# A change to a kernel

A Trainium2 kernel in raw Bass. Each change is traced through the code before it is run; then its result is given, and at the end why.

## The inputs

From the reference program:

~~~python
kernel_name = 'mk_seq_preln_d2_jaxref_r8_a6b657'
~~~

The reference program's inputs, by name, type and shape:

~~~text
L0_attn_x: float32 [32, 256, 128]
L0_attn_qkv_w: float32 [128, 384]
L0_attn_qkv_b: float32 [384]
L0_attn_proj_w: float32 [128, 128]
L0_attn_proj_b: float32 [128]
L0_ffn_Wp1: float32 [128, 128]
L0_ffn_bp1: float32 [128]
L0_ffn_Wp2: float32 [128, 8]
L0_ffn_bp2: float32 [8]
L0_ffn_W1: float32 [8, 128, 256]
L0_ffn_b1: float32 [8, 256]
L0_ffn_W2: float32 [8, 256, 128]
L0_ffn_b2: float32 [8, 128]
L0_ffn_Wo: float32 [128, 128]
L0_ffn_bo: float32 [128]
L1_attn_time_decay: float32 [128]
L1_attn_time_mix_k: float32 [128]
L1_attn_time_mix_v: float32 [128]
L1_attn_time_mix_r: float32 [128]
L1_attn_Wk: float32 [128, 128]
L1_attn_Wv: float32 [128, 128]
L1_attn_Wr: float32 [128, 128]
L1_attn_Wo: float32 [128, 128]
L1_ffn_router_ln_scale: float32 [128]
L1_ffn_router_ln_bias: float32 [128]
L1_ffn_router_w: float32 [8, 128]
L1_ffn_router_b: float32 [8]
L1_ffn_expert_ln_scale: float32 [8, 128]
L1_ffn_expert_ln_bias: float32 [8, 128]
L1_ffn_w1: float32 [8, 512, 128]
L1_ffn_b1: float32 [8, 512]
L1_ffn_w2: float32 [8, 128, 512]
L1_ffn_b2: float32 [8, 128]
~~~

## The kernel

This version passes the check below. Parts that the changes do not touch are left out, as marked.

~~~python
from contextlib import ExitStack
import concourse.bass as bass
from concourse import mybir
from concourse.alu_op_type import AluOpType as ALU
ACT = mybir.ActivationFunctionType
AX = mybir.AxisListType
F32 = mybir.dt.float32
BF16 = mybir.dt.bfloat16
I32 = mybir.dt.int32
U32 = mybir.dt.uint32
P = 128
N_BATCH, SEQ, C = 32, 256, 128
TOKENS = N_BATCH * SEQ
TPG = 4
GT = TPG * P
# ... lines 16 to 18 left out
TILES = TOKENS // P
HEADS = 16
HD = C // HEADS
# ... lines 22 to 37 left out
E_SLOTS = 256
SUB = E_SLOTS // P
CAP = TOKENS + E_SLOTS
ROW = C + 1
TOP = 2
# ... lines 43 to 49 left out
class Chip:
    def __init__(self, nc):
        self.nc = nc
        self.phase = ""
    def sb(self, ctx, name, shape, dt):
        return ctx.enter_context(self.nc.sbuf_tensor(self.phase + name, shape, dt))
    def ps(self, ctx, name, shape, dt=F32):
        return ctx.enter_context(self.nc.psum_tensor(self.phase + name, shape, dt))
    def sem(self, ctx, name):
# ... lines 59 to 64 stand in the diff
    return v.rearrange("(p a) -> p a", a=1)
def wait(eng, sem, count):
    if isinstance(count, int):
        eng.wait_ge(sem, count)
        return
    held = eng.to_reg(count)
    eng.wait_ge(sem, held)
    eng.free_register(held)
# ... lines 73 to 80 left out
def newton_rsqrt(eng, always, sem, done, y, var, tmp):
    for n in range(NEWTON):
        eng.tensor_tensor(tmp[:, 2 * n], y[:, n], y[:, n], ALU.mult).then_inc(sem, 1)
        done += 1
        wait_apart(eng, always, sem, done)
        eng.tensor_tensor(tmp[:, 2 * n + 1], tmp[:, 2 * n], var, ALU.mult).then_inc(sem, 1)
        done += 1
        wait_apart(eng, always, sem, done)
        eng.tensor_scalar(tmp[:, 2 * n], tmp[:, 2 * n + 1], -0.5, 1.5, ALU.mult, ALU.add).then_inc(sem, 1)
        done += 1
        wait_apart(eng, always, sem, done)
        eng.tensor_tensor(y[:, n + 1], y[:, n], tmp[:, 2 * n], ALU.mult).then_inc(sem, 1)
# ... lines 93 to 96 left out
def attention(nc, chip, X, ident, x_in, qkv_w, qkv_b, proj_w, proj_b):
    qscale = float(HD) ** -0.5
    with ExitStack() as ctx:
        def sb(name, shape, dt=F32):
            return chip.sb(ctx, name, shape, dt)
# ... lines 102 to 122 left out
        CD = chip.dram("shift_rows", [GROUPS, C_ROWS, HEADS, GT], BF16)
# ... lines 124 to 127 left out
        def sem(name):
            return chip.sem(ctx, "a_" + name)
# ... lines 130 to 144 left out
        def tile_cols(t):
            return slice(t * P, (t + 1) * P)
# ... lines 147 to 158 left out
        def _(sp):
            xv = x_in.rearrange("b (t p) c -> p (b t) c", p=P)
            def load_x(n):
                a, b = X_CHUNKS[n]
                sp.dma_start(X[:, a * TPG:b * TPG, :], xv[:, a * TPG:b * TPG, :]).then_inc(x_chunk[n], 16)
            load_x(0)
            for dst, src in ((Wqkv[:, :], qkv_w), (Wproj[:, :], proj_w), (vb[:, :], rows(qkv_b[2 * C:3 * C])),
                             (pb[:, :], rows(proj_b))):
                sp.dma_start(dst, src).then_inc(weights_in, 16)
            for n, dst in enumerate((qb, kb)):
                for half in range(2):
                    src = qkv_b[n * C:(n + 1) * C].rearrange("(j i d a) -> i d j a", i=2, d=HD, a=1)[half]
                    sp.dma_start(dst[half * HALF:(half + 1) * HALF, :], src, allow_slow_non_contiguous=True).then_inc(weights_in, 16)
# ... lines 172 to 194 left out
            def shift_in(g, buf):
                sp.wait_ge(ct_stored, (g + 1) * 16)
                for half in range(2):
                    src = CD[bass.ds(g, 1)].rearrange("g r (j i) t -> i (g r) j t", i=2)[half]
                    at = HALF * half + K_ROWS
                    sp.dma_start(QP[at:at + C_ROWS, buf, half], src).then_inc(shifted, 16)
# ... lines 201 to 226 left out
        def _(pool):
            nc.gpsimd.memset(V[:, :, :, :, HD:VW], 1.0).then_inc(ones_set, 1)
            def norm(g, chunk=None):
# ... lines 230 to 233 left out
                nc.gpsimd.tensor_copy(Xs[:, :, :], X[:, bass.ds(g * TPG, TPG), :]).then_inc(xs_copied, 1)
                wait_apart(pool, ones_set, xs_copied, g + 1)
                nc.gpsimd.tensor_tensor(X[:, bass.ds(g * TPG, TPG), :], Xs[:, :, :],
                                        pb[:, :].unsqueeze(1).to_broadcast([P, TPG, C]), ALU.add).then_inc(x_biased, 1)
                wait_apart(pool, ones_set, aggr, (g + 1) * TPG)
                base = g * (NEWTON_OPS + 2)
                nc.gpsimd.tensor_scalar(var[:, :], mv[:, :, 1], LN_EPS, None, ALU.add).then_inc(newton, 1)
                wait_apart(pool, ones_set, newton, base + 1)
                nc.gpsimd.tensor_scalar(ny[:, 0, :].bitcast(I32), var[:, :].bitcast(I32), -0.5, RSQRT_SEED,
                                        ALU.mult, ALU.add).then_inc(newton, 1)
                wait_apart(pool, ones_set, newton, base + 2)
                newton_rsqrt(nc.gpsimd, ones_set, newton, base + 2, ny, var[:, :], ntmp)
            def split(g):
                for n, (full, f, rem, part) in enumerate(((q_out, qf, qr, QS), (k_out, kf, kr, KS))):
                    base = g * 4 + 2 * n
                    wait_apart(pool, ones_set, full, (g + 1) * 2)
                    nc.gpsimd.tensor_tensor(rem[:, :], f[:, :], part[:, 0, :], ALU.subtract).then_inc(splits, 1)
                    wait_apart(pool, ones_set, splits, base + 1)
                    nc.gpsimd.tensor_copy(part[:, 1, :], rem[:, :]).then_inc(splits, 1)
                    wait_apart(pool, ones_set, splits, base + 2)
                    nc.gpsimd.tensor_tensor(part[:, 2, :], rem[:, :], part[:, 1, :], ALU.subtract)\
                        .then_inc(parts_ready, 1)
            def split_max(g, buf):
                wait_apart(pool, ones_set, max_out, (g + 1) * MAXU)
                wait_apart(pool, ones_set, ct_full, g)
                nc.gpsimd.tensor_scalar(CB[:, :, :], MX[:, buf, :, :], -1.0, None, ALU.mult).then_inc(shift, 1)
                wait_apart(pool, ones_set, shift, g * 4 + 1)
                nc.gpsimd.tensor_scalar(CM[:, :, 0, :], CB[:, :, :], 1.0, None, ALU.mult).then_inc(shift, 1)
                wait_apart(pool, ones_set, shift, g * 4 + 2)
                nc.gpsimd.tensor_tensor(CM[:, :, 1, :], MX[:, buf, :, :], CM[:, :, 0, :], ALU.add).then_inc(shift, 1)
# ... lines 264 to 354 left out
        def _(dve):
# ... lines 356 to 385 left out
            def heads(g, f):
# ... lines 387 to 393 left out
                for n in range(TPB):
                    nc.vector.tensor_tensor(
                        O[:, b * TPB + n, 2 * QUAD * half:2 * QUAD * (half + 1), :].rearrange("p (q c) d -> p q c d", q=2),
                        sums[:, n, :, :, 0:HD], REC[:, n, :, :].unsqueeze(3).to_broadcast([P, 2, QUAD, HD]),
                        ALU.mult).then_inc(o_out, 1)
# ... lines 399 to 447 left out
        def _(pe):
# ... lines 449 to 593 left out
                        pvt(g, 2, o_out, g * n_o + 2 * TPB)
            run(step, pe)
            g = GROUPS - 1
            pv(g, QUADS - 1, g % BUFS)
# ... lines 598 to 608 stand in the diff
        Wp1, Wp2, b1c, b2r = sb("Wp1", [C, C]), sb("Wp2", [C, EB]), sb("bp1c", [C, 1]), sb("bp2r", [P, EB])
        L, LN = sb("L", [N_BATCH, C]), sb("LN", [N_BATCH, C])
        LT, NT = sb("LT", [C, N_BATCH]), sb("NT", [C, N_BATCH])
        stat, mv, var = sb("nstat", [N_BATCH, 6]), sb("nmv", [N_BATCH, 2]), sb("nvar", [N_BATCH, 1])
        ny, ntmp = sb("nny", [N_BATCH, NEWTON + 1, 1]), sb("nntmp", [N_BATCH, 2 * NEWTON, 1])
        logits, best, index = sb("logits", [N_BATCH, EB]), sb("best", [N_BATCH, 8]), sb("index", [N_BATCH, 8], U32)
        last_rows = chip.dram("last_rows", [N_BATCH, C], F32)
        PT, PN = (chip.ps(ctx, n, [P, GT]) for n in ("npt", "npn"))
# ... lines 617 to 630 stand in the diff
            for dst, src in ((Wp1[:, :], Wp1d), (Wp2[:, :], Wp2d), (b1c[:, :], column(bp1)), (b2r[:, :], rows(bp2))):
                sp.dma_start(dst, src).then_inc(w_in, 16)
# ... lines 633 to 644 stand in the diff
        @block.vector
        def _(dve):
            dve.wait_ge(w_in, 64)
            dve.wait_ge(rows_in, 16)
# ... lines 649 to 652 left out
            nc.vector.tensor_scalar(var[:, :], mv[:, 1:2], LN_EPS, None, ALU.add).then_inc(chain, 1)
            dve.wait_ge(chain, 3)
            nc.vector.tensor_scalar(ny[:, 0, :].bitcast(I32), var[:, :].bitcast(I32), -0.5, RSQRT_SEED,
                                    ALU.mult, ALU.add).then_inc(newton, 1)
            dve.wait_ge(newton, 1)
            newton_rsqrt(nc.vector, w_in, newton, 1, ny, var[:, :], ntmp)
            nc.vector.tensor_scalar(LN[:, :], L[:, :], mv[:, 0:1], ny[:, NEWTON, 0:1], ALU.subtract, ALU.mult)\
                .then_inc(chain, 1)
            dve.wait_ge(t_full, 1)
            nc.vector.tensor_copy(LT[:, :], PT[:, 0:N_BATCH]).then_inc(t_out, 1)
            dve.wait_ge(l_full, 1)
            nc.vector.tensor_tensor(logits[:, :], PT[0:N_BATCH, 0:EB], b2r[0:N_BATCH, :], ALU.add).then_inc(chain, 1)
            dve.wait_ge(chain, 5)
# ... lines 666 to 694 stand in the diff
            pe.wait_ge(chain, 4)
            nc.tensor.transpose(PT[:, 0:N_BATCH], LN[:, :], ident[0:N_BATCH, 0:N_BATCH]).then_inc(t_full, 1)
            pe.wait_ge(t_out, 1)
# ... lines 698 to 731 stand in the diff
    NB = FT + 1
    ER = t["L1_ffn_router_w"].shape[0]
    LAST = 6
    with ExitStack() as ctx:
        def sb(name, shape, dt=F32):
            return chip.sb(ctx, name, shape, dt)
        W1e, W2e = sb("W1e", [P, 2, BPG, F]), sb("W2e", [P, 2, BPG, FT, C])
        biases, Be = sb("biases", [P, E, NB]), sb("Be", [P, 2, BPG, NB])
        brow = sb("brow", [E, NB, P])
        sel = sb("sel", [1, N_BATCH], U32)
        Wo, bo, one_row = sb("Wo", [P, C]), sb("bo", [1, C]), sb("one_row", [1, P])
# ... lines 743 to 757 left out
        revi, rev = sb("revi", [P, ER], I32), sb("rev", [P, ER])
        starti = sb("starti", [P, ER], I32)
        tri, ones = sb("tri", [P, P]), sb("ones", [P, P])
        trib, onesb = sb("trib", [P, P], BF16), sb("onesb", [P, P], BF16)
        keep = sb("keep", [P, ER, TPG + 1])
        D1, SX = sb("D1", [P, ER, TPG + 1]), sb("SX", [P, ER, TPG + 1])
        SL, slot = sb("SL", [P, TPG, ER]), sb("slot", [P, TOP, TPG])
        SI = sb("SI", [P, 2, TOP, TPG], U32)
        head, headi, start, count = sb("head", [1, ER]), sb("headi", [1, ER], U32), sb("start", [1, ER]), sb("count", [1, ER])
        padi, pad, ends, gain = sb("padi", [1, ER], I32), sb("pad", [1, ER]), sb("ends", [1, ER]), sb("gain", [1, ER])
        one, ioti, iot = sb("one", [1, ER]), sb("ioti", [1, NT], I32), sb("iot", [1, NT])
# ... lines 769 to 774 stand in the diff
        WM = sb("WM", [P, 2, 2, C])
        rest = sb("rest", [P, 2])
        TH, MM = sb("TH", [P, TPG, C]), sb("MM", [P, TPG, C])
# ... lines 778 to 780 left out
        PT, PR_, PO, PVV, PG, PQ = (chip.ps(ctx, n, [P, GT]) for n in ("bpt", "bpr", "bpo", "bpv", "bpg", "bpq"))
        PH = [chip.ps(ctx, f"bph{n}", [P, GT]) for n in range(BPG)]
        def sem(name):
            return chip.sem(ctx, "b_" + name)
# ... lines 785 to 792 left out
        (hn_added, ht_full, ht_out, h1_full, g_out, r_full, r_out, o_full, x_ffn, yt_full, yt_out, scanned,
         v_full, v_out, gate_full, gate_out, o2_full, gated, x_rwkv, zt_full, zt_out, lg_full, lg_out,
         z_copied, goals_in, chain, masked, ranks_full, placed, run_in, scattered, xa_in, xf_back, xr_back) = (sem(n) for n in (
# ... lines 796 to 802 stand in the diff
            return m[:, bass.ds(g * TPG, TPG), :]
        def tiles1(m, g):
            return m[:, bass.ds(g * TPG, TPG)]
# ... lines 806 to 818 left out
        def _(sp):
# ... lines 820 to 828 left out
            for dst, src in loads:
                sp.dma_start(dst, src).then_inc(w_in, 16)
            sp.dma_start(sel[:, :], chosen.rearrange("b a -> a b")).then_inc(sel_in, 16)
# ... lines 832 to 857 left out
            sp.wait_ge(pads_in, 16 * ER)
        @block.gpsimd
        def _(pool):
            pool.wait_ge(w_in, 16 * (N_IN - 1))
            nc.gpsimd.memset(zero[:, :], 0.0).then_inc(zero_set, 1)
            nc.gpsimd.iota(revi[:, :], pattern=[[-1, ER]], base=ER, channel_multiplier=0).then_inc(consts, 1)
            nc.gpsimd.iota(starti[:, :], pattern=[[CAP, ER]], base=0, channel_multiplier=0).then_inc(consts, 1)
# ... lines 865 to 869 left out
            nc.gpsimd.iota(ioti[:, :], pattern=[[E_SLOTS, NT]], base=0, channel_multiplier=0).then_inc(consts, 1)
# ... lines 871 to 874 left out
            nc.gpsimd.memset(empty[:, :, C:ROW].bitcast(I32), 4 * TOKENS).then_inc(pad_set, 1)
            nc.gpsimd.affine_select(out=tri[:, :], in_=tri[:, :], compare_op=ALU.is_gt, fill=0.0, base=0,
                                    pattern=[[1, P]], channel_multiplier=-1).then_inc(consts, 1)
            def rsqrts(k, r):
                norms = [n for n in range(3) if at(r, 2 * n)]
                for n in norms:
# ... lines 881 to 885 left out
                    nc.gpsimd.tensor_scalar(var[:, n * TPG:(n + 1) * TPG], mv[n][:, :, 1], slope, least,
                                            ALU.mult, ALU.add).then_inc(var_set[n], 1)
# ... lines 888 to 890 left out
                nc.gpsimd.tensor_scalar(ny[:, 0, part].bitcast(I32), var[:, part].bitcast(I32), -0.5, RSQRT_SEED,
                                        ALU.mult, ALU.add).then_inc(newton, 1)
# ... lines 893 to 895 left out
            def add_norm(g):
                wait_apart(pool, w_in, applied[0], (g + 1) * TPG)
                wait_apart(pool, w_in, xa_in, g + 1)
                nc.gpsimd.tensor_tensor(tiles(X, g), tiles(X, g), HN[:, :, :], ALU.add).then_inc(hn_added, 1)
# ... lines 900 to 923 left out
        def _(act):
# ... lines 925 to 930 left out
            nc.scalar.activation(decb[:, :], zero[:, :], ACT.Identity, bias=dec[:, 0:1]).then_inc(act_set, 1)
            def turned(g, full, out, dst, used, per):
# ... lines 933 to 935 left out
                nc.scalar.copy(dst[:, :], PT[:, :]).then_inc(out, 1)
            def ahead(g, r):
                if not (isinstance(g, int) and g < 2):
                    act.wait_ge(applied[0], (g - 1) * TPG)
                nc.scalar.copy(XA[:, r % 2], tiles(X, g)).then_inc(xa_in, 1)
            def back(g, full, src, out):
                act.wait_ge(full, g + 1)
                nc.scalar.copy(tiles(X, g), src[:, :, :]).then_inc(out, 1)
            def gelus(g, b, r):
# ... lines 945 to 948 left out
                for n in range(FT):
                    nc.scalar.activation(G[:, b, n, :], PH[b][:, n * SEQ:(n + 1) * SEQ], ACT.Gelu,
                                         bias=Be[:, r % 2, b, n:n + 1]).then_inc(g_out, 1)
            def reasoned(g, r):
# ... lines 953 to 955 left out
                for b in range(BPG):
                    nc.scalar.activation(RT[:, b * SEQ:(b + 1) * SEQ], PR_[:, b * SEQ:(b + 1) * SEQ], ACT.Identity,
                                         bias=Be[:, r % 2, b, FT:NB]).then_inc(r_out, 1)
            def values(g):
# ... lines 960 to 962 left out
                nc.scalar.copy(VT[:, :], PVV[:, :]).then_inc(v_out, 1)
# ... lines 964 to 969 left out
            def copies(g, r):
# ... lines 971 to 973 left out
                for n in range(TOP):
                    nc.scalar.copy(ZX[:, r % 2, n, :, 0:C], ZN[:, :, :]).then_inc(z_copied, 1)
            def step(k, r):
# ... lines 977 to 992 left out
                if at(r, 1):
                    reasoned(k - 1, r - 1)
                if at(r, 4):
# ... lines 996 to 1001 stand in the diff
        def _(dve):
            dve.wait_ge(w_in, 16 * (N_IN - 1))
            dve.wait_ge(pe_set, 1)
            nc.vector.tensor_copy(biases[:, :, :].rearrange("p e n -> p n e"),
                                  PT[:, 0:NB * E].rearrange("p (n e) -> p n e", n=NB)).then_inc(dve_set, 1)
            dve.wait_ge(pe_set, 2)
            nc.vector.tensor_copy(WT[:, :, :], PO[:, 0:3 * C].rearrange("p (n c) -> p n c", n=3)).then_inc(dve_set, 1)
            for n, m in enumerate((tmv, tmr)):
                nc.vector.tensor_scalar(rest[:, n:n + 1], m[:, :], -1.0, 1.0, ALU.mult, ALU.add).then_inc(mix_set, 1)
            dve.wait_ge(mix_set, 2)
            dve.wait_ge(dve_set, 2)
            for n, m in enumerate((tmv, tmr)):
                nc.vector.tensor_scalar(WM[:, n, 0, :], WT[:, n, :], m[:, 0:1], None, ALU.mult).then_inc(mix_set, 1)
                nc.vector.tensor_scalar(WM[:, n, 1, :], WT[:, n, :], rest[:, n:n + 1], None, ALU.mult).then_inc(mix_set, 1)
# ... lines 1016 to 1018 left out
            nc.vector.tensor_copy(rwT[:, :], PG[:, 0:ER]).then_inc(dve_set, 1)
            nc.vector.tensor_scalar(rwS[:, :], PG[:, 0:ER], rls[:, 0:1], None, ALU.mult).then_inc(dve_set, 1)
            nc.vector.tensor_scalar(rlbb[:, :], ident[:, :], 0.0, rlb[:, 0:1], ALU.mult, ALU.add).then_inc(dve_set, 1)
            dve.wait_ge(pe_set, 4)
            nc.vector.tensor_tensor(rbias[:, :], PQ[:, 0:ER], rbr[:, :], ALU.add).then_inc(dve_set, 1)
# ... lines 1024 to 1053 left out
            def scan(g):
# ... lines 1055 to 1057 left out
                for b in range(BPG):
                    nc.vector.tensor_tensor_scan(ST[:, b, 1:SEQ + 1], decb[:, :], YT[:, b * SEQ:(b + 1) * SEQ], 0.0,
                                                 ALU.mult, ALU.add).then_inc(scanned, 1)
            def ffn_residual(g):
# ... lines 1062 to 1066 left out
                nc.vector.scalar_tensor_tensor(out=XF[:, :, :], in0=PO[:, :].rearrange("p (t c) -> p t c", t=TPG), scalar=0.3,
                                               in1=tiles(X, g), op0=ALU.mult, op1=ALU.add).then_inc(x_ffn, 1)
                dve.wait_ge(x_ffn, g + 1)
            def rwkv_residual(g):
                dve.wait_ge(gate_out, g + 1)
                dve.wait_ge(o2_full, g + 1)
                nc.vector.scalar_tensor_tensor(out=MM[:, :, :], in0=TH[:, :, :], scalar=1.0,
                                               in1=PQ[:, :].rearrange("p (t c) -> p t c", t=TPG), op0=ALU.add,
                                               op1=ALU.mult).then_inc(gated, 1)
# ... lines 1076 to 1080 left out
                nc.vector.scalar_tensor_tensor(out=XR[:, :, :], in0=MM[:, :, :], scalar=0.5, in1=tiles(X, g),
                                               op0=ALU.mult, op1=ALU.add).then_inc(x_rwkv, 1)
# ... lines 1083 to 1087 left out
            def best_two(g, r):
# ... lines 1089 to 1094 left out
                nc.vector.tensor_tensor(L1[:, :, :], PT[:, 0:TPG * ER].rearrange("p (t e) -> p t e", t=TPG),
                                        over_t(rbias[:, :]), ALU.add).then_inc(lg_out, 1)
# ... lines 1097 to 1108 left out
                nc.vector.tensor_tensor(M12[:, :, :], M[:, 0, :, :], M[:, 1, :, :], ALU.add).then_inc(masked, 1)
# ... lines 1110 to 1114 left out
            def places(g, r):
# ... lines 1116 to 1122 left out
                link(nc.vector.tensor_copy(D1[:, :, 1:], PVV[:, TPG * ER:2 * TPG * ER].rearrange(
                    "p (t e) -> p e t", t=TPG)))
                dve.wait_ge(run_in, g + 1)
                link(nc.vector.tensor_tensor_scan(SX[:, :, :].rearrange("p e t -> p (e t)"),
                                                  keep[:, :, :].rearrange("p e t -> p (e t)"),
                                                  D1[:, :, :].rearrange("p e t -> p (e t)"), 0.0, ALU.mult, ALU.add))
                link(nc.vector.tensor_tensor(SL[:, :, :], PVV[:, 0:TPG * ER].rearrange("p (t e) -> p t e", t=TPG),
                                             SX[:, :, 0:TPG].rearrange("p e t -> p t e"), ALU.add))
                link(nc.vector.tensor_tensor(EQ2[:, :, :, :], M[:, :, :, :],
                                             SL[:, :, :].unsqueeze(1).to_broadcast([P, TOP, TPG, ER]), ALU.mult))
                link(nc.vector.tensor_reduce(slot[:, :, :], EQ2[:, :, :, :], AX.X, ALU.add))
# ... lines 1134 to 1140 stand in the diff
                if at(r, 2):
                    ffn_residual(k - 2)
                    norm_stats(1, k - 2, XF)
                if at(r, 4):
                    rwkv_residual(k - 4)
                    norm_stats(2, k - 4, XR)
                if at(r, 3):
                    scan(k - 3)
                if at(r, 5):
                    best_two(k - 5, r - 5)
                if at(r, 5):
                    places(k - 5, r - 5)
                if at(r, 0):
                    apply(0, k, XA[:, r % 2], HN, ht_full, 1)
# ... lines 1155 to 1187 left out
        def _(pe):
# ... lines 1189 to 1195 left out
            nc.tensor.transpose(PG[:, 0:ER], rw[:, :], ident[0:ER, 0:ER]).then_inc(pe_set, 1)
            wait(pe, dve_set, 7)
            nc.tensor.matmul(PQ[:, 0:ER], rlbb[:, :], rwT[:, :], start=True, stop=True).then_inc(pe_set, 1)
# ... lines 1199 to 1229 left out
            def ffn_out(g):
# ... lines 1231 to 1233 left out
                for n in range(TPG):
                    nc.tensor.matmul(PO[:, tile_cols(n)], RT[:, tile_cols(n)], Wo[:, :], start=True, stop=False)
                    mm = nc.tensor.matmul(PO[:, tile_cols(n)], one_row[:, :], bo[:, :], start=False, stop=True)
                mm.then_inc(o_full, 1)
            def ranks(g, free):
                wait(pe, masked, g + 1)
                wait(pe, v_out, free)
                m12 = M12[:, :, :].rearrange("p t e -> p (t e)")
                nc.tensor.matmul(PVV[:, 0:TPG * ER], trib[:, :], m12, start=True, stop=True)
# ... lines 1243 to 1248 stand in the diff
                    wait(pe, v_out, g)
                if at(r, 2):
                    wait(pe, placed, (g - 1) * 6)
                nc.tensor.matmul(PVV[:, :], WM[:, 0, 0, :], YT[:, :], start=True, stop=False)
                nc.tensor.matmul(PVV[:, :].rearrange("p (b s) -> p b s", b=BPG), WM[:, 0, 1, :], ST[:, :, 0:SEQ],
# ... lines 1254 to 1256 left out
                for n in range(TPG):
                    b, i = divmod(n, TPB)
                    nc.tensor.matmul(PG[:, tile_cols(n)], YT[:, tile_cols(n)], WM[:, 1, 0, :], start=True, stop=False)
                    mm = nc.tensor.matmul(PG[:, tile_cols(n)], ST[:, b, i * P:(i + 1) * P], WM[:, 1, 1, :],
                                          start=False, stop=True)
                mm.then_inc(gate_full, 1)
            def rwkv_out(g):
                wait(pe, v_out, g + 1)
                if not (isinstance(g, int) and g == 0):
                    wait(pe, gated, g)
                by_rows(PQ, VT, WT[:, 2, :], o2_full)
            def router(g):
                wait(pe, zt_out, g + 1)
# ... lines 1270 to 1275 stand in the diff
                    before = (lg_out, k - 5)
                elif at(r - 1, 3):
                    before = (yt_out, k - 3)
                elif at(r - 1, 1):
# ... lines 1280 to 1294 left out
                    turn(ZN, applied[2], zt_full, k - 5, *before)
                    router(k - 5)
                if at(r, 1):
# ... lines 1298 to 1305 stand in the diff
    TURN = 4
    LOAD = 8
    with ExitStack() as ctx:
        def sb(name, shape, dt=F32):
            return chip.sb(ctx, name, shape, dt)
        W1e, b1e, b2e = sb("W1x", [P, TURN, H]), sb("b1x", [P, TURN, HT]), sb("b2x", [P, E, C])
        IT = sb("IT", [P, TURN, SUB], U32)
        GX, GT_ = sb("GX", [P, TURN, SUB, ROW]), sb("GXT", [P, 2, E_SLOTS])
        HG = sb("HG", [P, 2, HT, E_SLOTS])
        YS = sb("YS", [P, 2, SUB, C])
# ... lines 1316 to 1318 left out
        PT = chip.ps(ctx, "xpt", [P, E_SLOTS])
# ... lines 1320 to 1339 left out
        def store(sp, n):
            sp.wait_ge(added, (n + 1) * LOAD)
            sp.dma_start(out.rearrange("b (t p) c -> p (b t) c", p=P)[:, n * LOAD:(n + 1) * LOAD, :],
                         X[:, n * LOAD:(n + 1) * LOAD, :]).then_inc(x_out, 16)
        block = ctx.enter_context(nc.Block())
        @block.sync
        def _(sp):
            def load_rows(j, r):
                row = sp.value_load(tile_row[0:1, bass.ds(j, 1)], min_val=0, max_val=E * CAP - E_SLOTS)
                if not early(j, 1):
                    wait_apart(sp, idx_ok, gathered, j * 16)
                if not early(j, TURN):
                    wait_apart(sp, idx_ok, t_full, j - (TURN - 1))
                    wait_apart(sp, idx_ok, tgt, j - (TURN - 1))
                sp.dma_start(GX[:, r % TURN, :, :], sorted_rows[bass.ds(row, E_SLOTS), :].rearrange("(n p) c -> p n c", p=P))\
                    .then_inc(gathered, 16)
            def load(j, r):
                e = sp.value_load(tile_expert[0:1, bass.ds(j, 1)], min_val=0, max_val=E - 1)
                if not early(j, 1):
                    wait_apart(sp, idx_ok, w1_in, j * 32)
                if not early(j, TURN):
                    wait_apart(sp, idx_ok, h_full, (j - (TURN - 1)) * HT)
                    wait_apart(sp, idx_ok, h_out, (j - (TURN - 1)) * HT)
                sp.dma_start(W1e[:, r % TURN, :], W1T[:, bass.ds(e, 1), :].rearrange("p e h -> p (e h)")).then_inc(w1_in, 16)
                sp.dma_start(b1e[:, r % TURN, :], B1[:, bass.ds(e, 1), :].rearrange("p e h -> p (e h)")).then_inc(w1_in, 16)
            def step(k, r):
# ... lines 1366 to 1368 left out
                if r == 0:
                    sp.dma_start(b2e[:, :, :], rows(b2)).then_inc(b2_in, 16)
            run(step, sp)
            sp.wait_ge(scattered, NT * SUB * 16)
# ... lines 1373 to 1384 left out
        def _(pool):
            def scatter(j, r):
                wait_apart(pool, idx_ok, tgt, j + 1)
                wait_apart(pool, idx_ok, y_out, j + 1)
                if not early(j, 1):
                    wait_apart(pool, idx_ok, scattered, j * SUB * 16)
# ... lines 1391 to 1399 left out
        def _(dve):
            dve.wait_ge(exped, 1)
            nc.vector.tensor_scalar(den[:, :], ed[:, :], 1.0, None, ALU.add).then_inc(gate_set, 1)
# ... lines 1403 to 1405 left out
            nc.vector.tensor_tensor(gates[:, 1, :], ed[:, :], gates[:, 0, :], ALU.mult).then_inc(gate_set, 1)
            dve.wait_ge(gate_set, 3)
            dve.wait_ge(b2_in, 16)
            def targets(j, r):
# ... lines 1410 to 1412 left out
                nc.vector.tensor_copy(IT[:, r % TURN, :], GX[:, r % TURN, :, C].bitcast(U32)).then_inc(tgt, 1)
            def results_out(j, r):
# ... lines 1415 to 1418 left out
                bias = b2e[:, bass.ds(e, 1), :].to_broadcast([P, SUB, C])
                nc.vector.tensor_tensor(YS[:, r % 2, :, :], PY[r % 2][:, :].rearrange("p (n c) -> p n c", n=SUB),
                                        bias, ALU.add).then_inc(y_out, 1)
# ... lines 1422 to 1427 left out
            for n in range(TILES // LOAD):
                dve.wait_ge(y_in, 32 * (n + 1))
                for i in range(LOAD):
                    tile = n * LOAD + i
                    for k in range(2):
                        if k:
                            dve.wait_ge(mixed, tile + 1)
                        nc.vector.scalar_tensor_tensor(out=X[:, tile, :], in0=Y[:, n % 2, k, i, :],
                                                       scalar=gates[:, k, tile:tile + 1], in1=X[:, tile, :],
                                                       op0=ALU.mult, op1=ALU.add).then_inc((mixed, added)[k], 1)
        @block.scalar
        def _(act):
            nc.scalar.activation(ed[:, :], second_less_first[:, :], ACT.Exp).then_inc(exped, 1)
            def turned(j, r):
                act.wait_ge(t_full, j + 1)
                if not early(j, 2):
                    act.wait_ge(h_full, (j - 1) * HT)
                nc.scalar.copy(GT_[:, r % 2, :], PT[:, :]).then_inc(t_out, 1)
            def gelus(j, r):
# ... lines 1447 to 1449 left out
                for n in range(HT):
                    act.wait_ge(h_full, j * HT + (n + 1))
# ... lines 1452 to 1460 left out
        def _(pe):
# ... lines 1462 to 1468 left out
            def first_product(j, r):
                wait(pe, t_out, j + 1)
                wait(pe, w1_in, (j + 1) * 32)
                for n in range(HT):
                    if not early(j, 1):
                        wait(pe, h_out, (j - 1) * HT + (n + 1))
                    nc.tensor.matmul(PH[n][:, :], W1e[:, r % TURN, n * P:(n + 1) * P], GT_[:, r % 2, :], start=True, stop=True)\
                        .then_inc(h_full, 1)
            def second_product(j, r):
                e = pe.value_load(tile_expert[0:1, bass.ds(j, 1)], min_val=0, max_val=E - 1)
                wait(pe, h_out, (j + 1) * HT)
# ... lines 1480 to 1494 left out
def network(nc, t, out):
    chip = Chip(nc)
    nc.disable_value_cache = True
    chosen = chip.dram("chosen", [N_BATCH, 1], U32)
    E, H, _ = t["L1_ffn_w1"].shape
    sorted_rows = chip.dram("sorted_rows", [E * CAP, ROW], F32)
    with ExitStack() as ctx:
        X = chip.sb(ctx, "X", [P, TILES, C], F32)
        ident = chip.sb(ctx, "ident", [P, P], F32)
        second_less_first = chip.sb(ctx, "second_less_first", [P, TILES], F32)
        NT = TOP * TOKENS // E_SLOTS + E - 1
        tile_expert, tile_row = (chip.sb(ctx, n, [1, NT], U32) for n in ("tile_expert", "tile_row"))
        id_zero, id_set = (chip.sem(ctx, n) for n in ("id_zero", "id_set"))
        with nc.Block() as block:
            @block.gpsimd
            def _(pool):
                nc.gpsimd.memset(ident[:, :], 0.0).then_inc(id_zero, 1)
                pool.wait_ge(id_zero, 1)
                nc.gpsimd.affine_select(out=ident[:, :], in_=ident[:, :], compare_op=ALU.not_equal, fill=1.0,
                                        base=0, pattern=[[-1, P]], channel_multiplier=1).then_inc(id_set, 1)
                pool.wait_ge(id_set, 1)
# ... lines 1516 to 1529 stand in the diff
    import concourse.bacc as _bacc
    from concourse import mybir as _mybir
    from concourse.bass_utils import run_bass_kernel_spmd as _run
    nc = _bacc.Bacc("TRN2", target_bir_lowering=False, num_devices=1)
    arrays, args = {}, {}
    for name in sorted(inputs):
        a = _np.ascontiguousarray(inputs[name])
        arrays[f"in_{name}"] = a
        args[name] = nc.dram_tensor(f"in_{name}", a.shape, _mybir.dt.from_np(a.dtype), kind="ExternalInput").ap()
# ... lines 1539 to 1542 left out
~~~

## The check

Each version is built for the chip and then run in the instruction-level simulator with its race detector on. The run must end, and the outputs must be finite and agree with the reference within bounds. A version can fail by a data race, a semaphore race, a deadlock, NaN or inf, wrong values, a read of memory that it has not written, or a refusal by the build. The simulator fills memory that was never written with NaN and refuses most reads of bytes that still belong to an earlier tile.

## Change 1, to the kernel above

~~~diff
--- before.py
+++ after.py
@@ -59,6 +59,14 @@
         return ctx.enter_context(self.nc.semaphore(name))
     def dram(self, name, shape, dt):
         return self.nc.dram_tensor(name, shape, dt, kind="Internal").ap()
+class Routed:
+    def __init__(self, chip, ctx, E, H):
+        self.w1, self.w2 = chip.sb(ctx, "w1_raw", [P, E, H // P, C], F32), chip.sb(ctx, "w2_raw", [P, E, H], F32)
+        self.norm_rows, self.bias_rows = chip.sb(ctx, "norm_rows", [E, 2, C], F32), chip.sb(ctx, "bias_rows", [E, H], F32)
+        self.rows_in = chip.sem(ctx, "routed_rows_in")
+        self.expert_in = [chip.sem(ctx, f"routed_expert_in{e}") for e in range(E)]
+        self.W1T, self.W2T = (chip.sb(ctx, n, [P, E, H], F32) for n in ("W1T", "W2T"))
+        self.B1 = chip.sb(ctx, "B1", [P, E, H // P], F32)
 def rows(v):
     return bass.AP(tensor=v.tensor, offset=v.offset, ap=[[0, P]] + [list(x) for x in v.ap])
 def column(v):
@@ -598,11 +606,9 @@
             pvt(g, FILLS - 1, o_out, TPB * (FILLS * g + 3))
             ot(g, o_out, TPB * FILLS * GROUPS)
             proj(g)
-def prepare(nc, chip, X, ident, chosen, W1T, W2T, B1, t):
+def prepare(nc, chip, X, ident, chosen, routed, t):
     Wp1d, bp1, Wp2d, bp2 = t["L0_ffn_Wp1"], t["L0_ffn_bp1"], t["L0_ffn_Wp2"], t["L0_ffn_bp2"]
     EB = Wp2d.shape[1]
-    E, H, D = t["L1_ffn_w1"].shape
-    HT = H // P
     with ExitStack() as ctx:
         def sb(name, shape, dt=F32):
             return chip.sb(ctx, name, shape, dt)
@@ -617,14 +623,6 @@
         (w_in, rows_out, rows_in, chain, newton, t_full, t_out, n_full, n_out, l_full, found, stored) = (
             chip.sem(ctx, "n_" + n) for n in ("w_in rows_out rows_in chain newton t_full t_out n_full n_out l_full "
                                               "found stored").split())
-        R1, R2 = sb("R1", [P, E, HT, D]), sb("R2", [P, E, H])
-        lrow, brow = sb("lrow", [E, 2, D]), sb("b1row", [E, H])
-        lcol = sb("lcol", [P, 2, E])
-        PA, PB = ([chip.ps(ctx, f"f{n}{i}", [P, H]) for i in range(2)] for n in "ab")
-        PC, PD = chip.ps(ctx, "fc", [P, GT]), chip.ps(ctx, "fd", [P, GT])
-        (e_in, c_full, c_out, a_full, a_out, a_scaled, b_full, b_out, bias_full, bias_out) = (
-            chip.sem(ctx, "f_" + n) for n in "e_in c_full c_out a_full a_out a_scaled b_full b_out bias_full bias_out".split())
-        expert_in = [chip.sem(ctx, f"f_expert_in{e}") for e in range(E)]
         block = ctx.enter_context(nc.Block())
         @block.sync
         def _(sp):
@@ -633,12 +631,14 @@
             sp.dma_start(last_rows.rearrange("(a b) c -> a b c", a=1), X[P - 1:P, TPB - 1::TPB, :]).then_inc(rows_out, 16)
             sp.wait_ge(rows_out, 16)
             sp.dma_start(L[:, :], last_rows).then_inc(rows_in, 16)
-            for dst, src in ((lrow[:, 0, :], t["L1_ffn_expert_ln_scale"]), (lrow[:, 1, :], t["L1_ffn_expert_ln_bias"]),
-                             (brow[:, :], t["L1_ffn_b1"])):
-                sp.dma_start(dst, src).then_inc(e_in, 16)
-            for e in range(E):
-                sp.dma_start(R1[:, e, :, :], t["L1_ffn_w1"][e].rearrange("(n p) d -> p n d", p=P)).then_inc(expert_in[e], 16)
-                sp.dma_start(R2[:, e, :], t["L1_ffn_w2"][e]).then_inc(expert_in[e], 16)
+            for dst, src in ((routed.norm_rows[:, 0, :], t["L1_ffn_expert_ln_scale"]),
+                             (routed.norm_rows[:, 1, :], t["L1_ffn_expert_ln_bias"]),
+                             (routed.bias_rows[:, :], t["L1_ffn_b1"])):
+                sp.dma_start(dst, src).then_inc(routed.rows_in, 16)
+            for e, expert_in in enumerate(routed.expert_in):
+                sp.dma_start(routed.w1[:, e, :, :], t["L1_ffn_w1"][e].rearrange("(n p) d -> p n d", p=P))\
+                    .then_inc(expert_in, 16)
+                sp.dma_start(routed.w2[:, e, :], t["L1_ffn_w2"][e]).then_inc(expert_in, 16)
             sp.wait_ge(found, 1)
             sp.dma_start(chosen, index[:, 0:1]).then_inc(stored, 16)
             sp.wait_ge(stored, 16)
@@ -666,29 +666,11 @@
             nc.vector.max(best[:, :], logits[:, :]).then_inc(chain, 1)
             dve.wait_ge(chain, 6)
             nc.vector.max_index(index[:, :], best[:, :], logits[:, :]).then_inc(found, 1)
-            dve.wait_ge(c_full, 1)
-            nc.vector.tensor_copy(lcol[:, :, :], PC[:, 0:2 * E].rearrange("p (n e) -> p n e", n=2)).then_inc(c_out, 1)
-            nc.vector.tensor_copy(B1[:, :, :].rearrange("p e n -> p n e"),
-                                  PC[:, 2 * E:(2 + HT) * E].rearrange("p (n e) -> p n e", n=HT)).then_inc(c_out, 1)
-            for e in range(E):
-                dve.wait_ge(a_full, e + 1)
-                nc.vector.tensor_copy(W1T[:, e, :], PA[e % 2][:, :]).then_inc(a_out, 1)
-            dve.wait_ge(bias_full, E)
-            dve.wait_ge(c_out, 2)
-            nc.vector.tensor_tensor(B1[:, :, :], B1[:, :, :], PD[:, 0:E * HT].rearrange("p (e n) -> p e n", e=E), ALU.add)\
-                .then_inc(bias_out, 1)
-            dve.wait_ge(a_out, E)
-            for e in range(E):
-                nc.vector.tensor_scalar(W1T[:, e, :], W1T[:, e, :], lcol[:, 0, e:e + 1], None, ALU.mult)\
-                    .then_inc(a_scaled, 1)
         @block.scalar
         def _(act):
             act.wait_ge(w_in, 64)
             act.wait_ge(n_full, 1)
             nc.scalar.activation(NT[:, :], PN[:, 0:N_BATCH], ACT.Gelu, bias=b1c[:, 0:1]).then_inc(n_out, 1)
-            for e in range(E):
-                act.wait_ge(b_full, e + 1)
-                nc.scalar.copy(W2T[:, e, :], PB[e % 2][:, :]).then_inc(b_out, 1)
         @block.tensor
         def _(pe):
             pe.wait_ge(w_in, 64)
@@ -698,34 +680,10 @@
             nc.tensor.matmul(PN[:, 0:N_BATCH], Wp1[:, :], LT[:, :], start=True, stop=True).then_inc(n_full, 1)
             pe.wait_ge(n_out, 1)
             nc.tensor.matmul(PT[0:N_BATCH, 0:EB], NT[:, :], Wp2[:, :], start=True, stop=True).then_inc(l_full, 1)
-            pe.wait_ge(e_in, 48)
-            for n in range(2):
-                nc.tensor.transpose(PC[:, n * E:(n + 1) * E], lrow[:, n, :], ident[0:E, 0:E])
-            for n in range(HT):
-                mm = nc.tensor.transpose(PC[:, (2 + n) * E:(3 + n) * E], brow[:, n * P:(n + 1) * P], ident[0:E, 0:E])
-            mm.then_inc(c_full, 1)
-            def bias(e):
-                pe.wait_ge(a_out, e + 1)
-                for n in range(HT):
-                    mm = nc.tensor.matmul(PD[:, e * HT + n:e * HT + n + 1], W1T[:, e, n * P:(n + 1) * P],
-                                          lcol[:, 1, e:e + 1], start=True, stop=True)
-                mm.then_inc(bias_full, 1)
-            for e in range(E):
-                pe.wait_ge(expert_in[e], 32)
-                if e >= 2:
-                    pe.wait_ge(b_out, e - 1)
-                for n in range(HT):
-                    mm = nc.tensor.transpose(PA[e % 2][:, n * P:(n + 1) * P], R1[:, e, n, :], ident[:, :])
-                mm.then_inc(a_full, 1)
-                for n in range(HT):
-                    mm = nc.tensor.transpose(PB[e % 2][:, n * P:(n + 1) * P], R2[:, e, n * P:(n + 1) * P], ident[:, :])
-                mm.then_inc(b_full, 1)
-                if e == 0:
-                    pe.wait_ge(c_out, 1)
-                else:
-                    bias(e - 1)
-            bias(E - 1)
-def mixers(nc, chip, X, ident, chosen, sorted_rows, tile_expert, tile_row, second_less_first, t):
+def mixers(nc, chip, X, ident, chosen, sorted_rows, tile_expert, tile_row, second_less_first, routed, t):
+    W1T, W2T, B1 = routed.W1T, routed.W2T, routed.B1
+    HBLOCKS = W1T.shape[2] // P
+    FOLD = 2
     NT = tile_row.shape[1]
     E, _, F = t["L0_ffn_W1"].shape
     FT = F // P
@@ -769,6 +727,7 @@
         after, moved = sb("after", [1, NT, ER - 1]), sb("moved", [1, NT, ER - 1])
         cnt, shift, at_row = sb("cnt", [1, NT]), sb("shift", [1, NT]), sb("at_row", [1, NT])
         empty = sb("empty", [P, SUB, ROW])
+        lcol = sb("lcol", [P, 2, ER])
         HT, RT, YT, VT, ZT = (sb(n, [P, GT]) for n in ("HT", "RT", "YT", "VT", "ZT"))
         G = sb("G", [P, BPG, FT, SEQ])
         ST = sb("ST", [P, BPG, SEQ + 1])
@@ -796,7 +755,10 @@
              "hn_added ht_full ht_out h1_full g_out r_full r_out o_full x_ffn yt_full yt_out scanned "
              "v_full v_out gate_full gate_out o2_full gated x_rwkv zt_full zt_out lg_full lg_out z_copied goals_in "
              "chain masked ranks_full placed run_in scattered xa_in xf_back xr_back").split())
+        c_full, c_out, a_full, a_out, a_scaled, b_full, b_out, bias_full, bias_out = (
+            sem(n) for n in "c_full c_out a_full a_out a_scaled b_full b_out bias_full bias_out".split())
         N_IN = 15
+        COLS = ER * HBLOCKS
         def tile_cols(n):
             return slice(n * P, (n + 1) * P)
         def tiles(m, g):
@@ -996,6 +958,10 @@
                     back(k - 4, x_rwkv, XR, xr_back)
                 if at(r + 1, 0):
                     ahead(k + 1, r + 1)
+                if r * FOLD < ER:
+                    for e in range(r * FOLD, (r + 1) * FOLD):
+                        act.wait_ge(b_full, e + 1)
+                        nc.scalar.copy(W2T[:, e, :], PQ[:, :]).then_inc(b_out, 1)
             ahead(0, 0)
             run(step, act)
         @block.vector
@@ -1134,7 +1100,27 @@
                 if not (isinstance(g, int) and g < 2):
                     dve.wait_ge(scattered, (g - 1) * (16 * SHARE))
                 link(nc.vector.tensor_copy(SI[:, r % 2, :, :], slot[:, :, :]))
+            def fold(e):
+                if e == 0:
+                    dve.wait_ge(c_full, 1)
+                    nc.vector.tensor_copy(lcol[:, :, :], PVV[:, COLS:COLS + 2 * ER].rearrange("p (n e) -> p n e", n=2))\
+                        .then_inc(c_out, 1)
+                    nc.vector.tensor_copy(B1[:, :, :].rearrange("p e n -> p n e"), PVV[
+                        :, COLS + 2 * ER:COLS + (2 + HBLOCKS) * ER].rearrange("p (n e) -> p n e", n=HBLOCKS)).then_inc(c_out, 1)
+                dve.wait_ge(a_full, e + 1)
+                nc.vector.tensor_copy(W1T[:, e, :], PG[:, :]).then_inc(a_out, 1)
+                dve.wait_ge(bias_full, e + 1)
+                dve.wait_ge(c_out, 2)
+                dve.wait_ge(a_out, e + 1)
+                nc.vector.tensor_scalar(W1T[:, e, :], W1T[:, e, :], lcol[:, 0, e:e + 1], None, ALU.mult)\
+                    .then_inc(a_scaled, 1)
+                if e == ER - 1:
+                    nc.vector.tensor_tensor(B1[:, :, :], B1[:, :, :], PVV[:, 0:ER * HBLOCKS].rearrange("p (e n) -> p e n", e=ER),
+                                            ALU.add).then_inc(bias_out, 1)
             def step(k, r):
+                if r * FOLD < ER:
+                    for e in range(r * FOLD, (r + 1) * FOLD):
+                        fold(e)
                 if at(r, 0):
                     dve.wait_ge(xa_in, k + 1)
                     norm_stats(0, k, XA[:, r % 2])
@@ -1243,6 +1229,10 @@
                 nc.tensor.matmul(PVV[:, TPG * ER:2 * TPG * ER], onesb[:, :], m12, start=True, stop=True)\
                     .then_inc(ranks_full, 1)
             def values_gates(g, r):
+                if r == 0:
+                    wait(pe, bias_out, 1)
+                    wait(pe, a_out, ER)
+                    wait(pe, b_out, ER)
                 wait(pe, scanned, (g + 1) * BPG)
                 wait(pe, yt_out, g + 1)
                 if not (isinstance(g, int) and g == 0):
@@ -1270,6 +1260,32 @@
                 for n in range(TPG):
                     mm = nc.tensor.matmul(PT[:, n * ER:(n + 1) * ER], ZT[:, tile_cols(n)], rwS[:, :], start=True, stop=True)
                 mm.then_inc(lg_full, 1)
+            def fold(e):
+                if e == 0:
+                    wait(pe, routed.rows_in, 48)
+                    for n in range(2):
+                        nc.tensor.transpose(PVV[:, COLS + n * ER:COLS + (n + 1) * ER], routed.norm_rows[:, n, :],
+                                            ident[0:ER, 0:ER])
+                    for n in range(HBLOCKS):
+                        mm = nc.tensor.transpose(PVV[:, COLS + (2 + n) * ER:COLS + (3 + n) * ER],
+                                                 routed.bias_rows[:, n * P:(n + 1) * P], ident[0:ER, 0:ER])
+                    mm.then_inc(c_full, 1)
+                else:
+                    wait(pe, a_out, e)
+                    wait(pe, b_out, e)
+                wait(pe, routed.expert_in[e], 32)
+                for n in range(HBLOCKS):
+                    mm = nc.tensor.transpose(PG[:, tile_cols(n)], routed.w1[:, e, n, :], ident[:, :])
+                mm.then_inc(a_full, 1)
+                for n in range(HBLOCKS):
+                    mm = nc.tensor.transpose(PQ[:, tile_cols(n)], routed.w2[:, e, tile_cols(n)], ident[:, :])
+                mm.then_inc(b_full, 1)
+                wait(pe, a_out, e + 1)
+                wait(pe, c_out, 2)
+                for n in range(HBLOCKS):
+                    mm = nc.tensor.matmul(PVV[:, e * HBLOCKS + n:e * HBLOCKS + n + 1], W1T[:, e, tile_cols(n)], lcol[:, 1, e:e + 1],
+                                          start=True, stop=True)
+                mm.then_inc(bias_full, 1)
             def step(k, r):
                 before = (dve_set, 14)
                 if at(r - 1, 5):
@@ -1298,8 +1314,12 @@
                     second_product(k - 1, r - 1)
                 if at(r, 5):
                     ranks(k - 5, k - 3 if at(r, 4) else GROUPS)
+                if r * FOLD < ER:
+                    for e in range(r * FOLD, (r + 1) * FOLD):
+                        fold(e)
             run(step, pe)
-def routed_experts(nc, chip, idx_ok, X, ident, sorted_rows, second_less_first, tile_expert, tile_row, W1T, W2T, B1, b2, out, NT):
+def routed_experts(nc, chip, idx_ok, X, ident, sorted_rows, second_less_first, tile_expert, tile_row, routed, b2, out, NT):
+    W1T, W2T, B1 = routed.W1T, routed.W2T, routed.B1
     E, H = W1T.shape[1], W1T.shape[2]
     HT = H // P
     LAST = 4
@@ -1516,14 +1536,13 @@
         chip.phase = "attn_"
         attention(nc, chip, X, ident, t["L0_attn_x"], t["L0_attn_qkv_w"], t["L0_attn_qkv_b"],
                   t["L0_attn_proj_w"], t["L0_attn_proj_b"])
-        W1T, W2T = (chip.sb(ctx, n, [P, E, H], F32) for n in ("W1T", "W2T"))
-        B1 = chip.sb(ctx, "B1", [P, E, H // P], F32)
+        routed = Routed(chip, ctx, E, H)
         chip.phase = "prep_"
-        prepare(nc, chip, X, ident, chosen, W1T, W2T, B1, t)
+        prepare(nc, chip, X, ident, chosen, routed, t)
         chip.phase = "mix_"
-        mixers(nc, chip, X, ident, chosen, sorted_rows, tile_expert, tile_row, second_less_first, t)
+        mixers(nc, chip, X, ident, chosen, sorted_rows, tile_expert, tile_row, second_less_first, routed, t)
         chip.phase = "moe_"
-        routed_experts(nc, chip, id_set, X, ident, sorted_rows, second_less_first, tile_expert, tile_row, W1T, W2T, B1, t["L1_ffn_b2"], out, NT)
+        routed_experts(nc, chip, id_set, X, ident, sorted_rows, second_less_first, tile_expert, tile_row, routed, t["L1_ffn_b2"], out, NT)
 _OUT = ((32, 256, 128), "float32")
 def kernel(**inputs):
     import numpy as _np
~~~

### Trace

1. The diff in order.
- `Routed`: holds w1_raw, w2_raw, norm_rows, bias_rows, W1T, W2T, B1, `rows_in` and one `expert_in` per expert, for the whole network context.
- `prepare`: loses its staging tiles, PSUM tensors PA to PD, the `f_` semaphores and the fold code on DVE, ACT and PE. Its DMAs now fill the `routed` tiles.
- `mixers`: gains `lcol`, nine `b_` semaphores, `COLS = ER * HBLOCKS`, `FOLD = 2`.
- ACT `step`: two copies PQ to W2T at the end, for r*2 < ER.
- DVE `step`: two `fold(e)` at the start.
- PE: `values_gates` has new waits at r == 0, and `step` has two `fold(e)` at the end. Banks are PVV, PG, PQ.
- `routed_experts` and `network`: argument plumbing.

2. Shapes. PG has GT = 512 columns and is copied whole to `W1T[:, e, :]`, so H = 512 and HBLOCKS = 4. If ER is 8, COLS is 32: bias products are in PVV columns 0-31, norm columns in 32-47, b1 columns in 48-79. All fit one 2 KiB bank. Raw weights keep 2*8*512*4 = 32 KiB alive per partition, plus 3 KiB of rows. The full mixer total cannot be formed because tile lines are left out.

3. Do the DMA'd weights arrive before use? `rows_in` gets 3*16 = 48 and `wait(pe, routed.rows_in, 48)` matches. Each `expert_in[e]` gets two DMAs, 32, and `wait(pe, routed.expert_in[e], 32)` matches. All full counts on separate semaphores, so data has landed. Prepare's block need not wait, since the destinations outlive it.

4. Fold(e) inside itself. PE transposes into PVV, `c_full` 1; DVE copies lcol and B1, `c_out` 2; PE waits `c_out` 2 and `a_out` e+1 before the bias matmul, so no PE write meets those DVE reads in PVV. DVE scales W1T only after `bias_full` e+1, hence after PE read it. Each bias matmul has start=True on its own column and nothing accumulates across them, so clearing the bank's bits is harmless. The last add waits `bias_full` 8 and `c_out` 2. For e >= 1, PE waits `a_out` e and `b_out` e before rewriting PG and PQ. These close.

5. In which PE step is `values_gates(0)`? Its wait `bias_out` 1 needs fold(7), at the end of PE step 3. `ranks(k - 5, k - 3 ...)` waits `v_out` k-3, meaning groups through k-4 are out, so values run for group k-4 at step k, first at step 4. That is after fold(7), and the new waits cover the handover of PVV, PG and PQ to the mixers.

6. First trip, step 0: what precedes PE fold(0)? `before = (dve_set, 14)` feeds the turns. The pattern `turn(ZN, ..., k - 5, *before)` with `(lg_out, k - 5)` when `at(r - 1, 5)`, and the matching `at(r - 1, 3)` and `at(r - 1, 1)` arms, says the turn of HN handles group k-1 at step k. So at PE step 0 no turn is seen to run, and the turns' `dve_set` 14 wait is not met before fold(0). If the HN turn did run at step 0, it would wait for `applied[0]`, which DVE produces after its own fold(0), and that waits for `c_full` from PE: a hang instead.

7. Who still reads PG and PQ from setup? PE transposes rw into PG, then `wait(pe, dve_set, 7)`, then `matmul(PQ[:, 0:ER], rlbb, rwT)` as pe_set 4. DVE's rwT, rwS and rlbb come before its `wait_ge(pe_set, 4)`. The `dve_set` 7 wait plausibly covers the PG reads; the lines between are left out.

8. PQ: after pe_set 4, DVE issues `tensor_tensor(rbias[:, :], PQ[:, 0:ER], rbr...)`. Its `dve_set` increment comes after the one PE waited for, since rbias itself depends on the matmul after that wait. PE goes on to fold(0): `rows_in`, transposes to PVV, `expert_in[0]`, transposes to PG, then `transpose(PQ[:, tile_cols(n)], routed.w2[:, e, ...])`. For e == 0 the `else` waits are skipped, and `c_out` 2 is waited only after the PQ transposes. Neither DMA semaphore says anything about DVE. Thus a PE write of PQ columns 0-127 and a DVE read of PQ columns 0-7 have no printed ordering. The Trainium skill's PSUM page says engines touching one bank and quadrant together collide, and that semaphores must keep them apart. Lines 1199 to 1229 are left out and could hold a wait; none is printed.

9. Middle trip, step 2. PE fold(5) waits `b_out` 5, which ACT gives in its step 2 after its `back` calls. DVE fold(5) waits `a_full` 6 before `ffn_residual(0)` gives `x_ffn` 1. If ACT's left-out lines call `back(k - 2, x_ffn, ...)` at step 2, as `back(k - 4, x_rwkv, ...)` pairs with DVE's `rwkv_residual(k - 4)`, then ACT waits for DVE, DVE for PE, and PE for ACT: a cycle. The placement is not printed; a call one step later would avoid it.

10. Last trip, step 3: fold(7) gives `bias_out`, `a_out` 8 and `b_out` 8; PE step 4 takes them. `routed_experts` reads W1T, W2T and B1 in a later block. DVE's last scale of W1T precedes the rest of its stream and the block end, so nothing is open there.

11. Weighing. Two places look unsafe: the unguarded first write of PQ at step 0 against the setup read for rbias, and the possible three-engine cycle at step 2. The PQ one is met first and rests mostly on printed lines. The forecast is a race on PQ, with a hang as the next likeliest result.

Verdict before the run: it fails with a data race (chance of passing: 17 in 100).

### Result

The version deadlocked.

~~~text
DeadlockException: Deadlock detected!
simulate(): machine quiescent with 7 timeline(s) still parked — deadlock:
  Core 0: DVE waits for PE, PE waits for ACT, ACT waits for DVE.
  The program has branches, so an instruction said to be still to come may never run.
  Core 0: DVE is stuck at I-13859 (TensorCopy, kernel.py:1111): b_a_full (Sem229) is 5 and must be >= 6. PE I-16160 (Matmult, kernel.py:1278) would add 1, but comes 4 instructions after I-16156, where PE is stuck; 2 more instructions would add to it.
  Core 0: PE is stuck at I-16156 (EventSemaphore, just before kernel.py:1278): b_b_out (Sem233) is 4 and must be >= 5. ACT I-13050 (TensorCopy, kernel.py:964) would add 1, but comes 5 instructions after I-13042, where ACT is stuck; 3 more instructions would add to it.
  Core 0: ACT is stuck at I-13042 (TensorCopy, kernel.py:905): b_x_ffn (Sem201) is 0 and must be >= 1. DVE I-13877 (TensorScalarPtr, kernel.py:1033) would add 1, but comes 13 instructions after I-13859, where DVE is stuck; 11 more instructions would add to it.
  Core 0: SP is stuck at I-10892 (TensorLoad, kernel.py:798): b_r_out (Sem199) is 2 and must be >= 4. ACT I-13045 (Activation, kernel.py:919) would add 1, but comes 2 instructions after I-13042, where ACT is stuck; 21 more instructions would add to it.
  Core 0: PL is stuck at I-11654 (EventSemaphore, just before kernel.py:848): b_aggr0 (Sem178) is 8 and must be >= 12. DVE I-13871 (BNStatsAggregate, kernel.py:1007) would add 1, but comes 8 instructions after I-13859, where DVE is stuck; 39 more instructions would add to it.
~~~

## Trying a fix

Step 9 found this cycle: DVE lacks `b_a_full` 6, PE `b_b_out` 5, ACT `b_x_ffn` 1. A repair must put `ffn_residual` before DVE's `fold`, as ACT's copies follow `back`. Step 8's unproved PQ handover gets `dve_set` 14 as a guard.

~~~diff
--- before.py
+++ after.py
@@ -1119,7 +1119,4 @@
                                             ALU.add).then_inc(bias_out, 1)
             def step(k, r):
-                if r * FOLD < ER:
-                    for e in range(r * FOLD, (r + 1) * FOLD):
-                        fold(e)
                 if at(r, 0):
                     dve.wait_ge(xa_in, k + 1)
@@ -1137,4 +1134,7 @@
                 if at(r, 5):
                     places(k - 5, r - 5)
+                if r * FOLD < ER:
+                    for e in range(r * FOLD, (r + 1) * FOLD):
+                        fold(e)
                 if at(r, 0):
                     apply(0, k, XA[:, r % 2], HN, ht_full, 1)
@@ -1264,4 +1264,5 @@
                 if e == 0:
                     wait(pe, routed.rows_in, 48)
+                    wait(pe, dve_set, 14)
                     for n in range(2):
                         nc.tensor.transpose(PVV[:, COLS + n * ER:COLS + (n + 1) * ER], routed.norm_rows[:, n, :],
~~~

At step 2 DVE gives `x_ffn` 1 before `fold(4)`, so ACT can pass `back` and copy PQ, which lets PE reach `fold(5)`. PE had already finished its own products of step 2 without DVE's step 2. The extra wait needs 14 increments likely made in DVE's setup. The remaining risks are a left-out wait of step 3 that meets the moved folds, and a bank handover or race that the hang hid. A pass is more likely than not. Chance of passing: 82 in 100.

The patched version passed the check.

The run confirms that the moved folds cure the cycle; the patched version was not run on a chip. The cause's "A repair must put" is too strong: ACT's copies could likely go ahead of `back` instead. The `dve_set` 14 wait guesses at left-out lines, was never run alone, and may add more order than needed. DVE's folds now come after whatever residual, statistics and scan their step has.

## Why change 1 failed

Each engine's stream meets its waits in program order, so a wait also holds every increment that stands behind it. The rule comes from the code and the message. Before the change the folds ran in `prepare`, in a block with no `back` or `ffn_residual`, so no wait of the mixers could stand before an increment of the folds, and the two could not close a cycle. A chip would hang too, because the same waits can never be met.

The trace in hindsight. Step 9 found the real cycle, with the right values. Step 11 then ranked it second, as only possible, behind the PQ question of step 8. Its one open link was which ACT step holds the back copy for `x_ffn`. The printed `back(k - 4, x_rwkv, XR, xr_back)`, in the step where DVE runs `rwkv_residual(k - 4)`, and the ACT folds after it made step 2 the likely place.

Step 8 said rightly that no order is printed and that left-out lines could hold a wait; step 11 then took the missing printed wait for a missing order. The failing run got past fold(0) to fold(4) with no race reported. The patched version adds `wait(pe, dve_set, 14)` before the first PQ write, so its pass does not show whether the pair was ordered without that wait. What, if anything, ordered it before is not printed. Step 11's claim that the PQ fault "rests mostly on printed lines" was too strong. Whether a chip would ever collide there was not tested.

To carry over. When work shared by several engines is woven into a pipelined step, write each engine's order of waits and increments for one middle step and look for a cycle, above all where one engine has the new work first and another has it last.
